# A change to a kernel

A Trainium2 kernel in raw Bass. Each change is traced through the code before it is run; then its result is given, and at the end why.

## The inputs

From the reference program:

~~~python
kernel_name = 'mk_macaron_d1_jaxref_r8_d9ecf7'
~~~

The reference program's inputs, by name, type and shape:

~~~text
L0_attn_x: float32 [4, 1024, 128]
L0_attn_W_qkv: float32 [128, 384]
L0_ffn_wqkv: float32 [2, 128, 1536]
L0_ffn_q_scale: float32 [2, 64]
L0_ffn_k_scale: float32 [2, 64]
L0_ffn_wo: float32 [2, 512, 128]
L0_ffn_ln_g: float32 [2, 128]
L0_ffn_ln_b: float32 [2, 128]
L0_ffn_w1: float32 [2, 128, 682]
L0_ffn_b1: float32 [2, 682]
L0_ffn_w2: float32 [2, 341, 128]
L0_ffn_b2: float32 [2, 128]
~~~

## The kernel

This version passes the check below. Parts that the changes do not touch are left out, as marked.

~~~python
import numpy as np
import concourse.bass as bass
from concourse import mybir
from contextlib import ExitStack
SEQS, N_TOK, D = 4, 1024, 128
P = 128
TILES = N_TOK // P
GROUP = 4
GROUPS = TILES // GROUP
LAYERS = 2
HEADS, HEAD_D, WINDOW = 8, 64, 64
HALF = HEAD_D // 2
INNER = HEADS * HEAD_D
PAIRS = HEADS // 2
HID = int(D * 4 * 2 / 3)
HID_CHUNKS = [(0, 128), (128, 128), (256, HID - 256)]
N_CHUNKS = len(HID_CHUNKS)
B2_ROW = HID - 256
STEPS = 2 * LAYERS * TILES
LN_EPS = 1e-5
NORM2_MIN = 1e-24
MASKED = -1e30
SCORE_SCALE = float(D) ** -0.5
BANKS = 8
PAIR = 2
LOOK = 2
OFFSET = 6
SLOTS = 4
SET_UP = 2 + 4 * LAYERS
ZEROED = 10
def sequence_blocks():
    blocks = []
    for i in range(2):
        groups = range(i * GROUPS, (i + 1) * GROUPS)
        blocks += [[("input_stats", g) for g in groups], [("input_norm", g) for g in groups]]
        first, last = i * LAYERS * TILES, (i + 1) * LAYERS * TILES
        for n in range(first - LOOK, last + 3):
            ff = [n // GROUP - 1 if n % GROUP == k and first < n - k <= last else None for k in range(3)]
            steps = [("transpose_qk", n), ("transpose_probs", n - 1), ("ff_down", ff[2]), ("transpose_x", n + LOOK),
                     ("scores", n), ("ff_stats", ff[1]), ("mix_values", n - 1), ("rope_finish", n + 1),
                     ("probs_finish", n), ("ff_norm", ff[1]), ("project", n + LOOK), ("ff_transpose", ff[1]),
                     ("attend_out", n - 1), ("ff_shift", ff[0]), ("ff_up", ff[1])]
            blocks.append([(stage, m) if m is not None and (stage.startswith("ff_") or first <= m < last) else None
                           for stage, m in steps])
        blocks += [[("pass_out", g)] for g in groups]
        if i == 0:
            blocks += [[("global_stats", 0)], [("global_norm", 0), ("global_stats", 1), ("global_transpose", 0), ("global_project", 0)],
                       [("global_norm", 1), ("global_transpose", 1), ("global_project", 1)]]
            for t in range(TILES + 2):
                steps = [("global_scores", t), ("global_probs", t - 1), ("global_mix", t - 2)]
                blocks.append([(stage, m) if 0 <= m < TILES else None for stage, m in steps])
    return blocks
def stage_order():
    blocks = sequence_blocks()
    order = []
    for i in range(len(blocks) + OFFSET):
        pair = [blocks[i - s * OFFSET] if 0 <= i - s * OFFSET < len(blocks) else [] for s in range(PAIR)]
        for k in range(max(map(len, pair))):
            order += [(block[k][0], s, block[k][1]) for s, block in enumerate(pair) if k < len(block) and block[k]]
    return order
# ... lines 61 to 95 left out
class Sequence:
    def __init__(self, sb, s):
        def own(name, shape):
            return sb(f"{name}{s}", shape, mybir.dt.float32)
        self.s = s
        self.x = own("x", [P, TILES, D])
        self.y = own("y", [P, TILES, D])
        self.hT = own("hT", [P, N_TOK + 1])
        self.v_odd = own("v_odd", [P, SLOTS, INNER])
        self.v_even = own("v_even", [P, SLOTS, INNER])
        self.kT = own("kT", [P, PAIRS, WINDOW + SLOTS * P])
        self.qT = own("qT", [P, PAIRS, P])
        self.squares = own("squares", [P, 2 * INNER])
        self.norm2 = own("norm2", [P, 2 * HEADS])
        self.inv_norm = own("inv_norm", [P, 2 * HEADS])
        self.rope_a = own("rope_a", [P, 2 * INNER])
        self.rope_b = own("rope_b", [P, 2 * INNER])
# ... lines 113 to 119 left out
        self.shifted = own("shifted", [P, TILES, D])
        self.stats = own("stats", [P, GROUP, 6])
        self.mean_var = own("mean_var", [P, 2, GROUP, 2])
        self.var_eps = own("var_eps", [P, 2, GROUP])
        self.rstd = own("rstd", [P, 2, GROUP])
        self.normed = own("normed", [P, GROUP, D])
        self.nT = own("nT", [P, GROUP * P])
        self.g_kT = self.v_odd[:, 0:2, :].rearrange("p a b -> p (a b)")
        self.g_v = self.v_odd[:, 2:4, :].rearrange("p a b -> p (a b)").rearrange("p (t d) -> p t d", d=D)
        self.g_qT = self.v_even[:, 0:2, :].rearrange("p a b -> p (a b)")
# ... lines 130 to 136 left out
    def add_semaphores(self, sem):
        def own(name):
            return sem(f"{name}{self.s}")
        self.x_loaded = own("x_loaded")
        self.hT_ready = own("hT_ready")
        self.squares_ready = own("squares_ready")
        self.norm2_ready = own("norm2_ready")
        self.norm2_clipped = own("norm2_clipped")
# ... lines 145 to 162 left out
        self.eps_added = own("eps_added")
        self.rstd_ready = own("rstd_ready")
        self.normed_ready = own("normed_ready")
        self.nT_ready = own("nT_ready")
        self.ff_added = own("ff_added")
        self.x_updated = own("x_updated")
        self.gqkv_ready = own("gqkv_ready")
# ... lines 170 to 175 left out
        self.g_added = own("g_added")
        self.stored = own("stored")
def build(nc, x_in, out, w):
    fp32, bf16 = mybir.dt.float32, mybir.dt.bfloat16
    ALU, ACT, AX = mybir.AluOpType, mybir.ActivationFunctionType, mybir.AxisListType
    ORDER = stage_order()
    fills = [(what, s, m) for stage, s, m in ORDER for what in stage_banks(stage, m)]
    fill = {f: k for k, f in enumerate(fills)}
    ctx = ExitStack()
    with ctx:
        def sb(name, shape, dt=fp32):
            return ctx.enter_context(nc.sbuf_tensor(name, shape, dt))
        first_sem = []
        def sem(name):
            s = ctx.enter_context(nc.semaphore(name))
            first_sem.append(s)
            return s
        wqkv = sb("wqkv", [P, LAYERS, 3 * INNER])
        wo = sb("wo", [P, LAYERS, PAIRS, D])
        w1 = sb("w1", [P, LAYERS, 2 * HID])
        w2 = sb("w2", [P, LAYERS, N_CHUNKS, D])
        b1 = sb("b1", [P, LAYERS, 2, N_CHUNKS])
        ln_g = sb("ln_g", [P, LAYERS])
        ln_b = sb("ln_b", [P, LAYERS])
        gw = sb("gw", [P, 3 * D])
        ident = sb("ident", [P, P])
        ident16 = sb("ident16", [P, P], bf16)
        mask16 = sb("mask16", [P, 2 * 4 * P + P], bf16)
        window_mask = mask16[:, 0:512]
        first_mask = mask16[:, 512:1024]
        causal_mask = mask16[:, 1024:1152]
        cos_t = sb("cos_t", [P, LAYERS, TILES, 2, HEAD_D])
        sin_t = sb("sin_t", [P, LAYERS, TILES, 2, HEAD_D])
        minus_half = sb("minus_half", [P, 2 * HEADS])
        gate = sb("gate", [P, 2, GROUP * P])
        hid = sb("hid", [P, N_CHUNKS, GROUP * P])
        seqs = [Sequence(sb, s) for s in range(PAIR)]
        q0 = seqs[0]
        cos_raw = q0.v_odd[:, 0:2, :].rearrange("p a b -> p (a b)").rearrange("p (t j d) -> p t j d", t=TILES, j=2)
        sin_raw = q0.v_odd[:, 2:4, :].rearrange("p a b -> p (a b)").rearrange("p (t j d) -> p t j d", t=TILES, j=2)
        mask_f = q0.v_even[:, :, :].rearrange("p a b -> p (a b)")[:, 0:2 * 4 * P + P]
        qk_gain = q0.squares[:, 0:LAYERS * 4 * HEAD_D].rearrange("p (l a b d) -> p l a b d", l=LAYERS, a=2, b=2)
        banks = [ctx.enter_context(nc.psum_tensor(f"bank{i}", [P, 512], fp32)) for i in range(BANKS)]
        loaded = sem("loaded")
        set_up = sem("set_up")
        zeroed = sem("zeroed")
        seq_done = sem("seq_done")
        seq_idle = sem("seq_idle")
        seq_go = sem("seq_go")
        cleared_from = len(first_sem)
        full = [sem(f"full{b}") for b in range(BANKS)]
        gate_ready = sem("gate_ready")
        hid_ready = sem("hid_ready")
        for q in seqs:
            q.add_semaphores(sem)
        cleared = [s.num for s in first_sem[cleared_from:]]
        assert cleared == list(range(cleared[0], cleared[0] + len(cleared)))
        def pass_of(n):
            return n // (LAYERS * TILES)
        def layer_of(n):
            return n // TILES % LAYERS
        ln_no, through_no, ff_no = {}, {}, {}
        for stage, s, m in ORDER:
            if stage in ("input_stats", "ff_stats", "global_stats"):
                ln_no[stage, s, m] = sum(key[1] == s for key in ln_no)
            if stage in ("ff_norm", "global_norm"):
                through_no[stage, s, m] = sum(key[1] == s for key in through_no)
            if stage == "ff_up":
                ff_no[s, m] = len(ff_no)
        ff_stages = [(stage, s, m) for stage, s, m in ORDER if stage in ("ff_up", "ff_down")]
# ... lines 246 to 250 left out
        def read_by(what, s, m):
# ... lines 252 to 256 left out
            if kind in ("Gs", "Gp"):
                return (q.gexp_ready if kind == "Gs" else q.gpT_ready, g_unit[m, c])
            if kind in ("ffT", "GxT"):
                return q.nT_ready, through_no["ff_norm" if kind == "ffT" else "global_norm", s, m] + 1
            return {
                "xT": (q.hT_ready, 2 * m + 2),
                "q": (q.products_ready, 6 * m + 3),
                "k": (q.products_ready, 6 * m + 6),
                "v": (q.v_ready, m + 1),
# ... lines 266 to 277 left out
        def bank(what, q, m):
            return banks[fill[what, q.s, m] % BANKS]
        def take_bank(pe, what, q, m):
            k = fill[what, q.s, m]
            if k >= BANKS:
                pe.wait_ge(*read_by(*fills[k - BANKS]))
            return banks[k % BANKS]
        def filled(ins, what, q, m):
            ins.then_inc(full[fill[what, q.s, m] % BANKS], 1)
        def wait_full(eng, what, q, m):
            k = fill[what, q.s, m]
            eng.wait_ge(full[k % BANKS], k // BANKS + 1)
            return banks[k % BANKS]
        def end_sequence(eng, it):
            eng.sem_inc(seq_done, 1)
            eng.wait_ge(seq_go, it + 1)
        block = ctx.enter_context(nc.Block())
        @block.sync
        def _(sp):
            for dst, src in ((ident[:, :], w["ident"]), (wqkv[:, :, :], w["wqkv"]),
                             (cos_raw[:, :, :, :], w["cos"]), (sin_raw[:, :, :, :], w["sin"]),
                             (qk_gain[:, :, :, :, :], w["qk_gain"]), (mask_f[:, :], w["masks"]),
                             (wo[:, :, :, :], w["wo"]), (w1[:, :, :], w["w1"]),
                             (w2[:, :, :, :], w["w2"]), (b1[:, :, :, :], w["b1"]),
                             (ln_g[:, :], w["ln_g"]), (ln_b[:, :], w["ln_b"]), (gw[:, :], w["gw"])):
                sp.dma_start(dst, src).then_inc(loaded, 16)
            with sp.Fori(0, SEQS // PAIR) as it:
                for q in seqs:
                    sp.dma_start(q.x[:, :, :], x_in[bass.ds(PAIR * it + q.s, 1), :, :].rearrange("s (t p) d -> p (s t) d", p=P)).then_inc(q.x_loaded, 16)
                for stage, s, m in ORDER:
                    q = seqs[s]
                    if stage == "project":
                        slot, slot_before = m % SLOTS, (m - 1) % SLOTS
                        sp.wait_ge(q.v_ready, m + 1)
                        if m >= SLOTS:
                            wait_full(sp, "oT", q, m - SLOTS)
                        if m % TILES > 0:
                            sp.dma_start(q.v_even[0:64, slot, :], q.v_odd[64:128, slot_before, :]).then_inc(q.v_shifted[slot], 16)
                        sp.dma_start(q.v_even[64:128, slot, :], q.v_odd[0:64, slot, :]).then_inc(q.v_shifted[slot], 16)
                    if stage == "ff_shift":
                        g = m % GROUPS
                        a = GROUP * g
                        sp.wait_ge(q.attended, GROUP * (m + 1))
                        up = q.shifted[:, :, 64:128]
                        src = q.y[:, :, 64:128]
                        sp.dma_start(q.shifted[:, a:a + GROUP, 0:64], q.y[:, a:a + GROUP, 0:64]).then_inc(q.y_shifted, 16)
                        sp.dma_start(up[16:128, a:a + GROUP, :], src[15:127, a:a + GROUP, :]).then_inc(q.y_shifted, 16)
                        sp.dma_start(up[1:16, a:a + GROUP, :], src[0:15, a:a + GROUP, :]).then_inc(q.y_shifted, 16)
                        last = min(GROUP, TILES - 1 - a)
                        sp.dma_start(up[0:1, a + 1:a + 1 + last, :], src[127:128, a:a + last, :]).then_inc(q.y_shifted, 16)
                    if stage == "pass_out" and m >= GROUPS:
                        g = m % GROUPS
                        sp.wait_ge(q.x_updated, m + 1)
                        sp.dma_start(out[bass.ds(PAIR * it + s, 1), g * 512:(g + 1) * 512, :].rearrange("s (t p) d -> p (s t) d", p=P),
                                     q.x[:, g * GROUP:(g + 1) * GROUP, :]).then_inc(q.stored, 16)
                for q in seqs:
                    sp.wait_ge(q.stored, 16 * GROUPS)
                sp.wait_ge(seq_done, 4 * it + 4)
                sp.sem_inc(seq_idle, 1)
                sp.sem_clear(range(cleared[0], cleared[-1] + 1))
                sp.sem_inc(seq_go, 1)
        @block.tensor
        def _(pe):
            pe.wait_ge(loaded, 16 * 13)
            pe.wait_ge(zeroed, ZEROED)
            pe.wait_ge(set_up, SET_UP)
            with pe.Fori(0, SEQS // PAIR) as it:
                for stage, s, m in ORDER:
# ... lines 346 to 353 left out
                        b = take_bank(pe, "xT", q, m)
                        filled(pe.transpose(b[:, 0:P], q.y[:, t, :], ident[:, :]), "xT", q, m)
                    if stage == "project":
                        pe.wait_ge(q.hT_ready, 2 * m + 2)
                        for j, what in enumerate("qkv"):
                            b = take_bank(pe, what, q, m)
                            mm = pe.matmul(b[:, :], q.hT[:, t * P:(t + 1) * P], wqkv[:, lay, j * INNER:(j + 1) * INNER],
                                           start=True, stop=True)
                            filled(mm, what, q, m)
                    if stage == "transpose_qk":
                        pe.wait_ge(q.roped_ready, m + 1)
# ... lines 365 to 370 left out
                    if stage == "scores":
                        pe.wait_ge(q.qT_ready, m + 1)
                        pe.wait_ge(q.kT_ready, m + 1)
                        for win in range(2):
                            b = take_bank(pe, f"s{win}", q, m)
                            mask = first_mask if t == 0 and win == 0 else window_mask
                            pe.matmul(b[:, :], ident16[:, :], mask, start=True, stop=True, skip_group_check=True)
                            k0 = m % SLOTS * P + win * WINDOW
                            for c in range(PAIRS):
                                for h in range(2):
                                    r = slice(64 * h, 64 * h + 64)
# ... lines 382 to 417 left out
                    if stage == "ff_transpose":
                        pe.wait_ge(q.normed_ready, ln_no["ff_stats", s, m] + 1)
                        b = take_bank(pe, "ffT", q, m)
                        for i in range(GROUP):
                            mm = pe.transpose(b[:, i * P:(i + 1) * P], q.normed[:, i, :], ident[:, :])
                        filled(mm, "ffT", q, m)
                    if stage == "ff_up":
                        pe.wait_ge(q.nT_ready, through_no["ff_norm", s, m] + 1)
                        for c, (at, size) in enumerate(HID_CHUNKS):
                            for what, base in ((f"gate{c}", HID), (f"lin{c}", 0)):
                                b = take_bank(pe, what, q, m)
                                mm = pe.matmul(b[0:size, :], w1[:, lay, base + at:base + at + size], q.nT[:, :],
                                               start=True, stop=True)
                                filled(mm, what, q, m)
                    if stage == "ff_down":
                        pe.wait_ge(hid_ready, N_CHUNKS * (ff_no[s, m] + 1))
# ... lines 434 to 440 left out
                    if stage == "global_transpose":
                        pe.wait_ge(q.normed_ready, ln_no["global_stats", s, m] + 1)
                        b = take_bank(pe, "GxT", q, m)
                        for i in range(GROUP):
                            mm = pe.transpose(b[:, i * P:(i + 1) * P], q.normed[:, i, :], ident[:, :])
                        filled(mm, "GxT", q, m)
                    if stage == "global_project":
                        pe.wait_ge(q.nT_ready, through_no["global_norm", s, m] + 1)
                        for j, what in enumerate(("Gq", "Gk")):
                            b = take_bank(pe, what, q, m)
                            filled(pe.matmul(b[:, :], gw[:, j * D:(j + 1) * D], q.nT[:, :], start=True, stop=True), what, q, m)
                        b = take_bank(pe, "Gv", q, m)
                        for i in range(GROUP):
                            mm = pe.matmul(b[:, i * P:(i + 1) * P], q.nT[:, i * P:(i + 1) * P], gw[:, 2 * D:3 * D],
                                           start=True, stop=True)
                        filled(mm, "Gv", q, m)
                    if stage == "global_scores":
# ... lines 458 to 482 left out
                end_sequence(pe, it)
        @block.scalar
        def _(act):
            act.wait_ge(loaded, 16 * 13)
            act.wait_ge(zeroed, ZEROED)
            act.wait_ge(set_up, SET_UP)
            with act.Fori(0, SEQS // PAIR) as it:
                for stage, s, m in ORDER:
                    q = seqs[s]
                    t = m % TILES
                    lay = layer_of(m)
                    if stage == "transpose_x":
                        b = wait_full(act, "xT", q, m)
                        act.activation(q.hT[0:64, t * P:(t + 1) * P], b[0:64, 0:P], ACT.Copy).then_inc(q.hT_ready, 1)
                        ins = act.activation(q.hT[64:128, t * P + 1:(t + 1) * P + 1], b[64:128, 0:P], ACT.Copy)
                        ins.then_inc(q.hT_ready, 1)
                    if stage == "project":
                        if m:
                            act.wait_ge(q.norm2_ready, m)
# ... lines 502 to 508 left out
                    if stage == "transpose_qk":
                        b = wait_full(act, "qT", q, m)
                        ins = act.activation(q.qT[:, :, :], b[:, :].rearrange("p (c q) -> p c q", c=PAIRS), ACT.Copy)
                        ins.then_inc(q.qT_ready, 1)
                        b = wait_full(act, "kT", q, m)
                        kT_new = b[:, :].rearrange("p (c k) -> p c k", c=PAIRS)
                        at = WINDOW + m % SLOTS * P
                        ins = act.activation(q.kT[:, :, at:at + P], kT_new, ACT.Copy)
                        if m % SLOTS == SLOTS - 1:
                            ins = act.activation(q.kT[:, :, 0:WINDOW], kT_new[:, :, WINDOW:P], ACT.Copy)
                        ins.then_inc(q.kT_ready, 1)
                    if stage == "scores":
# ... lines 521 to 535 left out
                        lay = m // GROUPS % LAYERS
                    if stage == "ff_transpose":
                        b = wait_full(act, "ffT", q, m)
                        ins = act.activation(q.nT[:, :], b[:, :], ACT.Identity, bias=ln_b[:, lay:lay + 1], scale=ln_g[:, lay:lay + 1])
                        ins.then_inc(q.nT_ready, 1)
                    if stage == "ff_up":
                        for c, (at, size) in enumerate(HID_CHUNKS):
                            b = wait_full(act, f"gate{c}", q, m)
# ... lines 544 to 547 left out
                            ins.then_inc(gate_ready, 1)
                    if stage == "global_transpose":
                        b = wait_full(act, "GxT", q, m)
                        ins = act.activation(q.nT[:, :], b[:, :], ACT.Copy)
                        ins.then_inc(q.nT_ready, 1)
                    if stage == "global_project":
                        a = m * GROUP
                        for what, dst in (("Gq", q.g_qT[:, a * P:a * P + 512]), ("Gk", q.g_kT[:, a * P:a * P + 512]),
# ... lines 556 to 568 left out
                end_sequence(act, it)
        @block.vector
        def _(dve):
            dve.wait_ge(loaded, 16 * 13)
            dve.tensor_copy(ident16[:, :], ident[:, :]).then_inc(set_up, 1)
            dve.tensor_copy(mask16[:, :], mask_f[:, :]).then_inc(set_up, 1)
            for lay in range(LAYERS):
                for raw, table, j in ((cos_raw, cos_t, 0), (sin_raw, sin_t, 1)):
                    for i in range(2):
                        gain = qk_gain[:, lay, j, i, :].unsqueeze(1).to_broadcast([P, TILES, HEAD_D])
                        dve.tensor_tensor(table[:, lay, :, i, :], raw[:, :, i, :], gain, ALU.mult).then_inc(set_up, 1)
            dve.wait_ge(set_up, SET_UP)
            dve.wait_ge(zeroed, ZEROED)
            def token_stats(q, unit, src):
                if unit:
                    dve.wait_ge(q.mean_var_ready, GROUP * unit)
                for i in range(GROUP):
                    dve.bn_stats(q.stats[:, i, :], src[:, i, :]).then_inc(q.stats_ready, 1)
                dve.wait_ge(q.stats_ready, GROUP * (unit + 1))
                for i in range(GROUP):
                    dve.bn_aggr(q.mean_var[:, unit % 2, i, :], q.stats[:, i, :]).then_inc(q.mean_var_ready, 1)
            def normalise(q, unit, src, dst):
                dve.wait_ge(q.rstd_ready, unit + 1)
                for i in range(GROUP):
                    ins = dve.tensor_scalar(dst[:, i, :], src[:, i, :], q.mean_var[:, unit % 2, i, 0:1], q.rstd[:, unit % 2, i:i + 1],
                                            ALU.subtract, ALU.mult)
                ins.then_inc(q.normed_ready, 1)
            with dve.Fori(0, SEQS // PAIR) as it:
                for stage, s, m in ORDER:
# ... lines 598 to 606 left out
                        token_stats(q, ln_no[stage, s, m], q.x[:, a:a + GROUP, :])
                    if stage == "input_norm":
                        normalise(q, ln_no["input_stats", s, m], q.x[:, a:a + GROUP, :], q.y[:, a:a + GROUP, :])
                    if stage == "project":
                        if m:
                            dve.wait_ge(q.roped_ready, m)
                        for j, what in enumerate("qk"):
# ... lines 614 to 659 left out
                        token_stats(q, ln_no[stage, s, m], q.shifted[:, a:a + GROUP, :])
                    if stage in ("ff_norm", "global_norm"):
                        if through_no[stage, s, m]:
                            dve.wait_ge(q.nT_ready, through_no[stage, s, m])
                    if stage == "ff_norm":
                        normalise(q, ln_no["ff_stats", s, m], q.shifted[:, a:a + GROUP, :], q.normed[:, :, :])
                    if stage == "ff_up":
                        lay = m // GROUPS % LAYERS
                        for c, (at, size) in enumerate(HID_CHUNKS):
# ... lines 669 to 690 left out
                        dve.wait_ge(q.x_updated, m + 1)
                        token_stats(q, ln_no[stage, s, m], q.x[:, a:a + GROUP, :])
                    if stage == "global_norm":
                        normalise(q, ln_no["global_stats", s, m], q.x[:, a:a + GROUP, :], q.normed[:, :, :])
                    if stage == "global_scores":
                        for c in range(m // GROUP + 1):
                            b = wait_full(dve, f"Gs{c}", q, m)
# ... lines 698 to 730 left out
        def _(pool):
            pool.wait_ge(set_up, SET_UP)
            parts = [(hid[64:128, N_CHUNKS - 1, :], 1.0),
                     (minus_half[:, :], -0.5)]
            for q in seqs:
                parts += [(q.hT[64:128, 0:1], 0.0),
                          (q.kT[:, :, 0:WINDOW], 0.0),
                          (q.v_even[0:64, 0, :], 0.0),
                          (q.shifted[0:1, 0, 64:128], 0.0)]
            assert len(parts) == ZEROED
            for i, (part, value) in enumerate(parts):
                if i:
                    pool.wait_ge(zeroed, i)
                pool.memset(part, value).then_inc(zeroed, 1)
            pool.wait_ge(zeroed, ZEROED)
            with pool.Fori(0, SEQS // PAIR) as it:
                for stage, s, m in ORDER:
                    q = seqs[s]
                    if stage == "project":
                        pool.wait_ge(q.norm2_ready, m + 1)
                        if m:
                            pool.wait_ge(q.roped_ready, m)
                        pool.tensor_scalar(q.inv_norm[:, :], q.norm2[:, :], NORM2_MIN, None, ALU.max).then_inc(q.norm2_clipped, 1)
                        pool.wait_ge(q.norm2_clipped, m + 1)
                        pool.tensor_tensor(q.inv_norm[:, :], q.inv_norm[:, :], minus_half[:, :], ALU.pow).then_inc(q.inv_norm_ready, 1)
                        pool.wait_ge(q.products_ready, 6 * (m + 1))
                        pool.tensor_tensor(q.rope_a[:, :], q.rope_a[:, :], q.rope_b[:, :], ALU.add).then_inc(q.rope_sum_ready, 1)
                    if stage == "probs_finish":
                        for win in range(2):
                            pool.wait_ge(q.inv_sum_ready, 2 * m + win + 1)
                            p = q.probs[:, win * PAIRS:(win + 1) * PAIRS, :]
                            inv = q.inv_sum[:, win * PAIRS:(win + 1) * PAIRS].unsqueeze(2).to_broadcast([P, PAIRS, P])
                            pool.tensor_tensor(p, p, inv, ALU.mult).then_inc(q.probs_ready, 1)
                    if (stage, s, m) in ln_no:
                        u = ln_no[stage, s, m]
                        pool.wait_ge(q.mean_var_ready, GROUP * (u + 1))
                        pool.tensor_scalar(q.var_eps[:, u % 2, :], q.mean_var[:, u % 2, :, 1], LN_EPS, None, ALU.add).then_inc(q.eps_added, 1)
                        pool.wait_ge(q.eps_added, u + 1)
                        if u >= 2:
                            pool.wait_ge(q.normed_ready, u - 1)
                        pool.tensor_tensor(q.rstd[:, u % 2, :], q.var_eps[:, u % 2, :], minus_half[:, 0:GROUP], ALU.pow).then_inc(q.rstd_ready, 1)
                end_sequence(pool, it)
def kernel(L0_attn_x, L0_attn_W_qkv, L0_ffn_wqkv, L0_ffn_q_scale, L0_ffn_k_scale, L0_ffn_wo, L0_ffn_ln_g,
# ... lines 774 to 781 left out
    base = ((half_idx + f(0.4 * HEAD_D)) / f(1.4 * HEAD_D)).astype(f)
# ... lines 783 to 791 left out
    window = np.where(inside, f(0), f(MASKED))
    first = np.where(inside & (j >= WINDOW), f(0), f(MASKED))
    causal = np.where(j <= np.arange(P)[:, None], f(0), f(MASKED))
    masks = np.concatenate([np.tile(window, (1, 4)), np.tile(first, (1, 4)), causal], axis=1).astype(f)
    def swap(a):
        return np.concatenate([a[:, HALF:], a[:, :HALF]], axis=1)
    qs, ks = np.asarray(L0_ffn_q_scale), np.asarray(L0_ffn_k_scale)
    gain = np.stack([np.stack([qs, ks], axis=1), np.stack([swap(qs), swap(ks)], axis=1)], axis=1)
    b1 = np.asarray(L0_ffn_b1)
    b1_cols = np.zeros((P, LAYERS, 2, N_CHUNKS), f)
    w2 = np.asarray(L0_ffn_w2)
    w2_rows = np.zeros((P, LAYERS, N_CHUNKS, D), f)
    for c, (at, size) in enumerate(HID_CHUNKS):
# ... lines 805 to 808 left out
    arrays = {
        "x": np.asarray(L0_attn_x),
        "wqkv": np.asarray(L0_ffn_wqkv).transpose(1, 0, 2),
        "wo": np.asarray(L0_ffn_wo).reshape(LAYERS, PAIRS, P, D).transpose(2, 0, 1, 3),
        "w1": np.asarray(L0_ffn_w1).transpose(1, 0, 2),
        "w2": w2_rows, "b1": b1_cols,
        "ln_g": np.asarray(L0_ffn_ln_g).T, "ln_b": np.asarray(L0_ffn_ln_b).T,
        "gw": np.asarray(L0_attn_W_qkv),
# ... lines 817 to 821 left out
    aps = {k: nc.dram_tensor(f"in_{k}", a.shape, mybir.dt.float32, kind="ExternalInput").ap() for k, a in arrays.items()}
    out = nc.dram_tensor("out_x", (SEQS, N_TOK, D), mybir.dt.float32, kind="ExternalOutput").ap()
# ... lines 824 to 827 left out
~~~

## The check

Each version is built for the chip and then run in the instruction-level simulator with its race detector on. The run must end, and the outputs must be finite and agree with the reference within bounds. A version can fail by a data race, a semaphore race, a deadlock, NaN or inf, wrong values, a read of memory that it has not written, or a refusal by the build. The simulator fills memory that was never written with NaN and refuses most reads of bytes that still belong to an earlier tile.

## Change 1, to the kernel above

~~~diff
--- before.py
+++ after.py
@@ -26,8 +26,12 @@
 LOOK = 2
 OFFSET = 6
 SLOTS = 4
-SET_UP = 2 + 4 * LAYERS
-ZEROED = 10
+K_SLOTS = 2
+W1_COLS = HID + N_CHUNKS * P
+SET_UP = 2 + 6 * LAYERS
+LOADS = 15
+SPLIT = 2 * LAYERS
+ZEROED = 13
 def sequence_blocks():
     blocks = []
     for i in range(2):
@@ -100,10 +104,11 @@
         self.s = s
         self.x = own("x", [P, TILES, D])
         self.y = own("y", [P, TILES, D])
-        self.hT = own("hT", [P, N_TOK + 1])
+        self.hT_hi = sb(f"hT_hi{s}", [P, K_SLOTS * P + 1], mybir.dt.float32r)
+        self.hT_lo = sb(f"hT_lo{s}", [P, K_SLOTS * P + 1], mybir.dt.float32r)
         self.v_odd = own("v_odd", [P, SLOTS, INNER])
         self.v_even = own("v_even", [P, SLOTS, INNER])
-        self.kT = own("kT", [P, PAIRS, WINDOW + SLOTS * P])
+        self.kT = own("kT", [P, PAIRS, WINDOW + K_SLOTS * P])
         self.qT = own("qT", [P, PAIRS, P])
         self.squares = own("squares", [P, 2 * INNER])
         self.norm2 = own("norm2", [P, 2 * HEADS])
@@ -122,8 +127,6 @@
         self.mean_var = own("mean_var", [P, 2, GROUP, 2])
         self.var_eps = own("var_eps", [P, 2, GROUP])
         self.rstd = own("rstd", [P, 2, GROUP])
-        self.normed = own("normed", [P, GROUP, D])
-        self.nT = own("nT", [P, GROUP * P])
         self.g_kT = self.v_odd[:, 0:2, :].rearrange("p a b -> p (a b)")
         self.g_v = self.v_odd[:, 2:4, :].rearrange("p a b -> p (a b)").rearrange("p (t d) -> p t d", d=D)
         self.g_qT = self.v_even[:, 0:2, :].rearrange("p a b -> p (a b)")
@@ -138,7 +141,8 @@
         def own(name):
             return sem(f"{name}{self.s}")
         self.x_loaded = own("x_loaded")
-        self.hT_ready = own("hT_ready")
+        self.hT_hi_ready = own("hT_hi_ready")
+        self.hT_lo_ready = own("hT_lo_ready")
         self.squares_ready = own("squares_ready")
         self.norm2_ready = own("norm2_ready")
         self.norm2_clipped = own("norm2_clipped")
@@ -163,7 +167,6 @@
         self.eps_added = own("eps_added")
         self.rstd_ready = own("rstd_ready")
         self.normed_ready = own("normed_ready")
-        self.nT_ready = own("nT_ready")
         self.ff_added = own("ff_added")
         self.x_updated = own("x_updated")
         self.gqkv_ready = own("gqkv_ready")
@@ -176,7 +179,7 @@
         self.g_added = own("g_added")
         self.stored = own("stored")
 def build(nc, x_in, out, w):
-    fp32, bf16 = mybir.dt.float32, mybir.dt.bfloat16
+    fp32, fp32r, bf16 = mybir.dt.float32, mybir.dt.float32r, mybir.dt.bfloat16
     ALU, ACT, AX = mybir.AluOpType, mybir.ActivationFunctionType, mybir.AxisListType
     ORDER = stage_order()
     fills = [(what, s, m) for stage, s, m in ORDER for what in stage_banks(stage, m)]
@@ -190,9 +193,11 @@
             s = ctx.enter_context(nc.semaphore(name))
             first_sem.append(s)
             return s
-        wqkv = sb("wqkv", [P, LAYERS, 3 * INNER])
+        wqkv_hi = sb("wqkv_hi", [P, LAYERS, 3 * INNER], fp32r)
+        wqkv_lo = sb("wqkv_lo", [P, LAYERS, 3 * INNER], fp32r)
         wo = sb("wo", [P, LAYERS, PAIRS, D])
-        w1 = sb("w1", [P, LAYERS, 2 * HID])
+        w1_hi = sb("w1_hi", [P, LAYERS, W1_COLS], fp32r)
+        w1_lo = sb("w1_lo", [P, LAYERS, W1_COLS], fp32r)
         w2 = sb("w2", [P, LAYERS, N_CHUNKS, D])
         b1 = sb("b1", [P, LAYERS, 2, N_CHUNKS])
         ln_g = sb("ln_g", [P, LAYERS])
@@ -200,30 +205,40 @@
         gw = sb("gw", [P, 3 * D])
         ident = sb("ident", [P, P])
         ident16 = sb("ident16", [P, P], bf16)
-        mask16 = sb("mask16", [P, 2 * 4 * P + P], bf16)
-        window_mask = mask16[:, 0:512]
-        first_mask = mask16[:, 512:1024]
-        causal_mask = mask16[:, 1024:1152]
+        mask16 = sb("mask16", [P, 3 * P], bf16)
+        window_mask = mask16[:, 0:P].unsqueeze(1).to_broadcast([P, PAIRS, P])
+        first_mask = mask16[:, P:2 * P].unsqueeze(1).to_broadcast([P, PAIRS, P])
+        causal_mask = mask16[:, 2 * P:3 * P]
         cos_t = sb("cos_t", [P, LAYERS, TILES, 2, HEAD_D])
         sin_t = sb("sin_t", [P, LAYERS, TILES, 2, HEAD_D])
         minus_half = sb("minus_half", [P, 2 * HEADS])
+        zero_col = sb("zero_col", [P, 1])
+        normed = sb("normed", [P, GROUP, D])
+        nT = sb("nT", [P, GROUP * P])
+        nT_hi = sb("nT_hi", [P, GROUP * P], fp32r)
+        nT_lo = sb("nT_lo", [P, GROUP * P], fp32r)
         gate = sb("gate", [P, 2, GROUP * P])
         hid = sb("hid", [P, N_CHUNKS, GROUP * P])
         seqs = [Sequence(sb, s) for s in range(PAIR)]
-        q0 = seqs[0]
+        q0, q1 = seqs
+        wqkv_raw = [v[:, :, :].rearrange("p a b -> p (a b)")[:, 0:3 * INNER] for v in (q1.v_odd, q1.v_even)]
+        w1_raw = [v[:, 0:W1_COLS] for v in (q1.rope_a, q1.rope_b)]
         cos_raw = q0.v_odd[:, 0:2, :].rearrange("p a b -> p (a b)").rearrange("p (t j d) -> p t j d", t=TILES, j=2)
         sin_raw = q0.v_odd[:, 2:4, :].rearrange("p a b -> p (a b)").rearrange("p (t j d) -> p t j d", t=TILES, j=2)
-        mask_f = q0.v_even[:, :, :].rearrange("p a b -> p (a b)")[:, 0:2 * 4 * P + P]
+        mask_f = q0.v_even[:, :, :].rearrange("p a b -> p (a b)")[:, 0:3 * P]
         qk_gain = q0.squares[:, 0:LAYERS * 4 * HEAD_D].rearrange("p (l a b d) -> p l a b d", l=LAYERS, a=2, b=2)
         banks = [ctx.enter_context(nc.psum_tensor(f"bank{i}", [P, 512], fp32)) for i in range(BANKS)]
         loaded = sem("loaded")
         set_up = sem("set_up")
+        rounded = sem("rounded")
         zeroed = sem("zeroed")
         seq_done = sem("seq_done")
         seq_idle = sem("seq_idle")
         seq_go = sem("seq_go")
         cleared_from = len(first_sem)
         full = [sem(f"full{b}") for b in range(BANKS)]
+        nT_ready = sem("nT_ready")
+        nT_lo_ready = sem("nT_lo_ready")
         gate_ready = sem("gate_ready")
         hid_ready = sem("hid_ready")
         for q in seqs:
@@ -239,7 +254,7 @@
             if stage in ("input_stats", "ff_stats", "global_stats"):
                 ln_no[stage, s, m] = sum(key[1] == s for key in ln_no)
             if stage in ("ff_norm", "global_norm"):
-                through_no[stage, s, m] = sum(key[1] == s for key in through_no)
+                through_no[stage, s, m] = len(through_no)
             if stage == "ff_up":
                 ff_no[s, m] = len(ff_no)
         ff_stages = [(stage, s, m) for stage, s, m in ORDER if stage in ("ff_up", "ff_down")]
@@ -257,9 +272,9 @@
             if kind in ("Gs", "Gp"):
                 return (q.gexp_ready if kind == "Gs" else q.gpT_ready, g_unit[m, c])
             if kind in ("ffT", "GxT"):
-                return q.nT_ready, through_no["ff_norm" if kind == "ffT" else "global_norm", s, m] + 1
+                return nT_ready, through_no["ff_norm" if kind == "ffT" else "global_norm", s, m] + 1
             return {
-                "xT": (q.hT_ready, 2 * m + 2),
+                "xT": (q.hT_lo_ready, 2 * m + 2),
                 "q": (q.products_ready, 6 * m + 3),
                 "k": (q.products_ready, 6 * m + 6),
                 "v": (q.v_ready, m + 1),
@@ -294,10 +309,10 @@
         block = ctx.enter_context(nc.Block())
         @block.sync
         def _(sp):
-            for dst, src in ((ident[:, :], w["ident"]), (wqkv[:, :, :], w["wqkv"]),
+            for dst, src in ((ident[:, :], w["ident"]), (wqkv_raw[0], w["wqkv"][:, 0, :]), (wqkv_raw[1], w["wqkv"][:, 1, :]),
                              (cos_raw[:, :, :, :], w["cos"]), (sin_raw[:, :, :, :], w["sin"]),
                              (qk_gain[:, :, :, :, :], w["qk_gain"]), (mask_f[:, :], w["masks"]),
-                             (wo[:, :, :, :], w["wo"]), (w1[:, :, :], w["w1"]),
+                             (wo[:, :, :, :], w["wo"]), (w1_raw[0], w["w1"][:, 0, :]), (w1_raw[1], w["w1"][:, 1, :]),
                              (w2[:, :, :, :], w["w2"]), (b1[:, :, :, :], w["b1"]),
                              (ln_g[:, :], w["ln_g"]), (ln_b[:, :], w["ln_b"]), (gw[:, :], w["gw"])):
                 sp.dma_start(dst, src).then_inc(loaded, 16)
@@ -338,7 +353,7 @@
                 sp.sem_inc(seq_go, 1)
         @block.tensor
         def _(pe):
-            pe.wait_ge(loaded, 16 * 13)
+            pe.wait_ge(loaded, 16 * LOADS)
             pe.wait_ge(zeroed, ZEROED)
             pe.wait_ge(set_up, SET_UP)
             with pe.Fori(0, SEQS // PAIR) as it:
@@ -354,11 +369,15 @@
                         b = take_bank(pe, "xT", q, m)
                         filled(pe.transpose(b[:, 0:P], q.y[:, t, :], ident[:, :]), "xT", q, m)
                     if stage == "project":
-                        pe.wait_ge(q.hT_ready, 2 * m + 2)
+                        pe.wait_ge(q.hT_hi_ready, 2 * m + 2)
+                        pe.wait_ge(q.hT_lo_ready, 2 * m + 2)
+                        cols = slice(m % K_SLOTS * P, (m % K_SLOTS + 1) * P)
                         for j, what in enumerate("qkv"):
                             b = take_bank(pe, what, q, m)
-                            mm = pe.matmul(b[:, :], q.hT[:, t * P:(t + 1) * P], wqkv[:, lay, j * INNER:(j + 1) * INNER],
-                                           start=True, stop=True)
+                            out_cols = slice(j * INNER, (j + 1) * INNER)
+                            pe.matmul(b[:, :], q.hT_hi[:, cols], wqkv_lo[:, lay, out_cols], start=True, stop=False)
+                            pe.matmul(b[:, :], q.hT_lo[:, cols], wqkv_hi[:, lay, out_cols], start=False, stop=False)
+                            mm = pe.matmul(b[:, :], q.hT_hi[:, cols], wqkv_hi[:, lay, out_cols], start=False, stop=True)
                             filled(mm, what, q, m)
                     if stage == "transpose_qk":
                         pe.wait_ge(q.roped_ready, m + 1)
@@ -374,8 +393,8 @@
                         for win in range(2):
                             b = take_bank(pe, f"s{win}", q, m)
                             mask = first_mask if t == 0 and win == 0 else window_mask
-                            pe.matmul(b[:, :], ident16[:, :], mask, start=True, stop=True, skip_group_check=True)
-                            k0 = m % SLOTS * P + win * WINDOW
+                            pe.matmul(b[:, :].rearrange("p (c k) -> p c k", c=PAIRS), ident16[:, :], mask, start=True, stop=True, skip_group_check=True)
+                            k0 = m % K_SLOTS * P + win * WINDOW
                             for c in range(PAIRS):
                                 for h in range(2):
                                     r = slice(64 * h, 64 * h + 64)
@@ -419,15 +438,18 @@
                         pe.wait_ge(q.normed_ready, ln_no["ff_stats", s, m] + 1)
                         b = take_bank(pe, "ffT", q, m)
                         for i in range(GROUP):
-                            mm = pe.transpose(b[:, i * P:(i + 1) * P], q.normed[:, i, :], ident[:, :])
+                            mm = pe.transpose(b[:, i * P:(i + 1) * P], normed[:, i, :], ident[:, :])
                         filled(mm, "ffT", q, m)
                     if stage == "ff_up":
-                        pe.wait_ge(q.nT_ready, through_no["ff_norm", s, m] + 1)
+                        pe.wait_ge(nT_ready, through_no["ff_norm", s, m] + 1)
+                        pe.wait_ge(nT_lo_ready, ff_no[s, m] + 1)
                         for c, (at, size) in enumerate(HID_CHUNKS):
                             for what, base in ((f"gate{c}", HID), (f"lin{c}", 0)):
                                 b = take_bank(pe, what, q, m)
-                                mm = pe.matmul(b[0:size, :], w1[:, lay, base + at:base + at + size], q.nT[:, :],
-                                               start=True, stop=True)
+                                cols = slice(base + at, base + at + P)
+                                pe.matmul(b[:, :], w1_lo[:, lay, cols], nT_hi[:, :], start=True, stop=False)
+                                pe.matmul(b[:, :], w1_hi[:, lay, cols], nT_lo[:, :], start=False, stop=False)
+                                mm = pe.matmul(b[:, :], w1_hi[:, lay, cols], nT_hi[:, :], start=False, stop=True)
                                 filled(mm, what, q, m)
                     if stage == "ff_down":
                         pe.wait_ge(hid_ready, N_CHUNKS * (ff_no[s, m] + 1))
@@ -442,16 +464,16 @@
                         pe.wait_ge(q.normed_ready, ln_no["global_stats", s, m] + 1)
                         b = take_bank(pe, "GxT", q, m)
                         for i in range(GROUP):
-                            mm = pe.transpose(b[:, i * P:(i + 1) * P], q.normed[:, i, :], ident[:, :])
+                            mm = pe.transpose(b[:, i * P:(i + 1) * P], normed[:, i, :], ident[:, :])
                         filled(mm, "GxT", q, m)
                     if stage == "global_project":
-                        pe.wait_ge(q.nT_ready, through_no["global_norm", s, m] + 1)
+                        pe.wait_ge(nT_ready, through_no["global_norm", s, m] + 1)
                         for j, what in enumerate(("Gq", "Gk")):
                             b = take_bank(pe, what, q, m)
-                            filled(pe.matmul(b[:, :], gw[:, j * D:(j + 1) * D], q.nT[:, :], start=True, stop=True), what, q, m)
+                            filled(pe.matmul(b[:, :], gw[:, j * D:(j + 1) * D], nT[:, :], start=True, stop=True), what, q, m)
                         b = take_bank(pe, "Gv", q, m)
                         for i in range(GROUP):
-                            mm = pe.matmul(b[:, i * P:(i + 1) * P], q.nT[:, i * P:(i + 1) * P], gw[:, 2 * D:3 * D],
+                            mm = pe.matmul(b[:, i * P:(i + 1) * P], nT[:, i * P:(i + 1) * P], gw[:, 2 * D:3 * D],
                                            start=True, stop=True)
                         filled(mm, "Gv", q, m)
                     if stage == "global_scores":
@@ -483,7 +505,11 @@
                 end_sequence(pe, it)
         @block.scalar
         def _(act):
-            act.wait_ge(loaded, 16 * 13)
+            act.wait_ge(loaded, 16 * LOADS)
+            for lay in range(LAYERS):
+                act.activation(wqkv_hi[:, lay, :], wqkv_raw[lay], ACT.Copy).then_inc(rounded, 1)
+            for lay in range(LAYERS):
+                act.activation(w1_hi[:, lay, :], w1_raw[lay], ACT.Copy).then_inc(rounded, 1)
             act.wait_ge(zeroed, ZEROED)
             act.wait_ge(set_up, SET_UP)
             with act.Fori(0, SEQS // PAIR) as it:
@@ -493,9 +519,13 @@
                     lay = layer_of(m)
                     if stage == "transpose_x":
                         b = wait_full(act, "xT", q, m)
-                        act.activation(q.hT[0:64, t * P:(t + 1) * P], b[0:64, 0:P], ACT.Copy).then_inc(q.hT_ready, 1)
-                        ins = act.activation(q.hT[64:128, t * P + 1:(t + 1) * P + 1], b[64:128, 0:P], ACT.Copy)
-                        ins.then_inc(q.hT_ready, 1)
+                        at = m % K_SLOTS * P
+                        act.activation(q.hT_hi[0:64, at:at + P], b[0:64, 0:P], ACT.Copy).then_inc(q.hT_hi_ready, 1)
+                        ins = act.activation(q.hT_hi[64:128, at + 1:at + P + 1], b[64:128, 0:P], ACT.Copy)
+                        if m % K_SLOTS == K_SLOTS - 1:
+                            before = b[64:128, P - 1:P] if t < TILES - 1 else zero_col[64:128, :]
+                            ins = act.activation(q.hT_hi[64:128, 0:1], before, ACT.Copy)
+                        ins.then_inc(q.hT_hi_ready, 1)
                     if stage == "project":
                         if m:
                             act.wait_ge(q.norm2_ready, m)
@@ -512,9 +542,9 @@
                         ins.then_inc(q.qT_ready, 1)
                         b = wait_full(act, "kT", q, m)
                         kT_new = b[:, :].rearrange("p (c k) -> p c k", c=PAIRS)
-                        at = WINDOW + m % SLOTS * P
+                        at = WINDOW + m % K_SLOTS * P
                         ins = act.activation(q.kT[:, :, at:at + P], kT_new, ACT.Copy)
-                        if m % SLOTS == SLOTS - 1:
+                        if m % K_SLOTS == K_SLOTS - 1:
                             ins = act.activation(q.kT[:, :, 0:WINDOW], kT_new[:, :, WINDOW:P], ACT.Copy)
                         ins.then_inc(q.kT_ready, 1)
                     if stage == "scores":
@@ -536,8 +566,9 @@
                         lay = m // GROUPS % LAYERS
                     if stage == "ff_transpose":
                         b = wait_full(act, "ffT", q, m)
-                        ins = act.activation(q.nT[:, :], b[:, :], ACT.Identity, bias=ln_b[:, lay:lay + 1], scale=ln_g[:, lay:lay + 1])
-                        ins.then_inc(q.nT_ready, 1)
+                        act.activation(nT_hi[:, :], b[:, :], ACT.Identity, bias=ln_b[:, lay:lay + 1], scale=ln_g[:, lay:lay + 1])
+                        ins = act.activation(nT[:, :], b[:, :], ACT.Identity, bias=ln_b[:, lay:lay + 1], scale=ln_g[:, lay:lay + 1])
+                        ins.then_inc(nT_ready, 1)
                     if stage == "ff_up":
                         for c, (at, size) in enumerate(HID_CHUNKS):
                             b = wait_full(act, f"gate{c}", q, m)
@@ -548,8 +579,8 @@
                             ins.then_inc(gate_ready, 1)
                     if stage == "global_transpose":
                         b = wait_full(act, "GxT", q, m)
-                        ins = act.activation(q.nT[:, :], b[:, :], ACT.Copy)
-                        ins.then_inc(q.nT_ready, 1)
+                        ins = act.activation(nT[:, :], b[:, :], ACT.Copy)
+                        ins.then_inc(nT_ready, 1)
                     if stage == "global_project":
                         a = m * GROUP
                         for what, dst in (("Gq", q.g_qT[:, a * P:a * P + 512]), ("Gk", q.g_kT[:, a * P:a * P + 512]),
@@ -569,7 +600,7 @@
                 end_sequence(act, it)
         @block.vector
         def _(dve):
-            dve.wait_ge(loaded, 16 * 13)
+            dve.wait_ge(loaded, 16 * LOADS)
             dve.tensor_copy(ident16[:, :], ident[:, :]).then_inc(set_up, 1)
             dve.tensor_copy(mask16[:, :], mask_f[:, :]).then_inc(set_up, 1)
             for lay in range(LAYERS):
@@ -577,6 +608,10 @@
                     for i in range(2):
                         gain = qk_gain[:, lay, j, i, :].unsqueeze(1).to_broadcast([P, TILES, HEAD_D])
                         dve.tensor_tensor(table[:, lay, :, i, :], raw[:, :, i, :], gain, ALU.mult).then_inc(set_up, 1)
+            for i, (lo, raw, hi) in enumerate([(wqkv_lo, wqkv_raw, wqkv_hi), (w1_lo, w1_raw, w1_hi)]):
+                for lay in range(LAYERS):
+                    dve.wait_ge(rounded, i * LAYERS + lay + 1)
+                    dve.tensor_tensor(lo[:, lay, :], raw[lay], hi[:, lay, :].bitcast(fp32), ALU.subtract).then_inc(set_up, 1)
             dve.wait_ge(set_up, SET_UP)
             dve.wait_ge(zeroed, ZEROED)
             def token_stats(q, unit, src):
@@ -607,6 +642,18 @@
                         token_stats(q, ln_no[stage, s, m], q.x[:, a:a + GROUP, :])
                     if stage == "input_norm":
                         normalise(q, ln_no["input_stats", s, m], q.x[:, a:a + GROUP, :], q.y[:, a:a + GROUP, :])
+                    if stage == "transpose_x":
+                        b = bank("xT", q, m)
+                        at = m % K_SLOTS * P
+                        dve.wait_ge(q.hT_hi_ready, 2 * m + 2)
+                        dve.tensor_tensor(q.hT_lo[0:64, at:at + P], b[0:64, 0:P], q.hT_hi[0:64, at:at + P].bitcast(fp32),
+                                          ALU.subtract).then_inc(q.hT_lo_ready, 1)
+                        if m % K_SLOTS == K_SLOTS - 1:
+                            before = b[64:128, P - 1:P] if t < TILES - 1 else zero_col[64:128, :]
+                            dve.tensor_tensor(q.hT_lo[64:128, 0:1], before, q.hT_hi[64:128, 0:1].bitcast(fp32), ALU.subtract)
+                        ins = dve.tensor_tensor(q.hT_lo[64:128, at + 1:at + P + 1], b[64:128, 0:P],
+                                                q.hT_hi[64:128, at + 1:at + P + 1].bitcast(fp32), ALU.subtract)
+                        ins.then_inc(q.hT_lo_ready, 1)
                     if stage == "project":
                         if m:
                             dve.wait_ge(q.roped_ready, m)
@@ -660,9 +707,12 @@
                         token_stats(q, ln_no[stage, s, m], q.shifted[:, a:a + GROUP, :])
                     if stage in ("ff_norm", "global_norm"):
                         if through_no[stage, s, m]:
-                            dve.wait_ge(q.nT_ready, through_no[stage, s, m])
+                            dve.wait_ge(nT_ready, through_no[stage, s, m])
                     if stage == "ff_norm":
-                        normalise(q, ln_no["ff_stats", s, m], q.shifted[:, a:a + GROUP, :], q.normed[:, :, :])
+                        normalise(q, ln_no["ff_stats", s, m], q.shifted[:, a:a + GROUP, :], normed[:, :, :])
+                    if stage == "ff_transpose":
+                        dve.wait_ge(nT_ready, through_no["ff_norm", s, m] + 1)
+                        dve.tensor_tensor(nT_lo[:, :], nT[:, :], nT_hi[:, :].bitcast(fp32), ALU.subtract).then_inc(nT_lo_ready, 1)
                     if stage == "ff_up":
                         lay = m // GROUPS % LAYERS
                         for c, (at, size) in enumerate(HID_CHUNKS):
@@ -691,7 +741,7 @@
                         dve.wait_ge(q.x_updated, m + 1)
                         token_stats(q, ln_no[stage, s, m], q.x[:, a:a + GROUP, :])
                     if stage == "global_norm":
-                        normalise(q, ln_no["global_stats", s, m], q.x[:, a:a + GROUP, :], q.normed[:, :, :])
+                        normalise(q, ln_no["global_stats", s, m], q.x[:, a:a + GROUP, :], normed[:, :, :])
                     if stage == "global_scores":
                         for c in range(m // GROUP + 1):
                             b = wait_full(dve, f"Gs{c}", q, m)
@@ -731,9 +781,10 @@
         def _(pool):
             pool.wait_ge(set_up, SET_UP)
             parts = [(hid[64:128, N_CHUNKS - 1, :], 1.0),
-                     (minus_half[:, :], -0.5)]
+                     (minus_half[:, :], -0.5), (zero_col[:, :], 0.0)]
             for q in seqs:
-                parts += [(q.hT[64:128, 0:1], 0.0),
+                parts += [(q.hT_hi[64:128, 0:1], 0.0),
+                          (q.hT_lo[64:128, 0:1], 0.0),
                           (q.kT[:, :, 0:WINDOW], 0.0),
                           (q.v_even[0:64, 0, :], 0.0),
                           (q.shifted[0:1, 0, 64:128], 0.0)]
@@ -792,12 +843,14 @@
     window = np.where(inside, f(0), f(MASKED))
     first = np.where(inside & (j >= WINDOW), f(0), f(MASKED))
     causal = np.where(j <= np.arange(P)[:, None], f(0), f(MASKED))
-    masks = np.concatenate([np.tile(window, (1, 4)), np.tile(first, (1, 4)), causal], axis=1).astype(f)
+    masks = np.concatenate([window, first, causal], axis=1).astype(f)
     def swap(a):
         return np.concatenate([a[:, HALF:], a[:, :HALF]], axis=1)
     qs, ks = np.asarray(L0_ffn_q_scale), np.asarray(L0_ffn_k_scale)
     gain = np.stack([np.stack([qs, ks], axis=1), np.stack([swap(qs), swap(ks)], axis=1)], axis=1)
     b1 = np.asarray(L0_ffn_b1)
+    w1_cols = np.zeros((P, LAYERS, W1_COLS), f)
+    w1_cols[:, :, :2 * HID] = np.asarray(L0_ffn_w1).transpose(1, 0, 2)
     b1_cols = np.zeros((P, LAYERS, 2, N_CHUNKS), f)
     w2 = np.asarray(L0_ffn_w2)
     w2_rows = np.zeros((P, LAYERS, N_CHUNKS, D), f)
@@ -810,7 +863,7 @@
         "x": np.asarray(L0_attn_x),
         "wqkv": np.asarray(L0_ffn_wqkv).transpose(1, 0, 2),
         "wo": np.asarray(L0_ffn_wo).reshape(LAYERS, PAIRS, P, D).transpose(2, 0, 1, 3),
-        "w1": np.asarray(L0_ffn_w1).transpose(1, 0, 2),
+        "w1": w1_cols,
         "w2": w2_rows, "b1": b1_cols,
         "ln_g": np.asarray(L0_ffn_ln_g).T, "ln_b": np.asarray(L0_ffn_ln_b).T,
         "gw": np.asarray(L0_attn_W_qkv),
~~~

### Trace

1. Hunks in order.
   - Constants: `K_SLOTS = 2`, `W1_COLS`, `SET_UP`, `LOADS`, `ZEROED`.
   - `hT` becomes `hT_hi`/`hT_lo`, both fp32r with 2 slots. `kT` shrinks to 2 slots.
   - `normed` and `nT` become shared by both sequences. `nT_hi`/`nT_lo` are added.
   - Semaphores: `hT_hi_ready`, `hT_lo_ready`, a shared `nT_ready`, `nT_lo_ready`, `rounded`.
   - `wqkv` and `w1` become hi/lo pairs, with raw loads staged in q1's `v_odd`, `v_even`, `rope_a`, `rope_b`.
   - Masks shrink to 384 columns and are broadcast.
   - `through_no` is counted over both sequences. `xT` is released by `hT_lo_ready`.
   - PE: three fp32r matmuls replace one in `project` and `ff_up`.
   - ACT: rounds the weights, `hT_hi` and `nT_hi`. DVE: subtracts to form the lo parts. Pool: extra memsets.
   - Host: `w1_cols`, short masks.

2. Set-up counts. The DMA list has 13 entries plus two extra from the splits, so 15 = `LOADS`. `set_up` gets 2 copies, 2·2·2 = 8 tables and 4 subtractions, so 14 = `2 + 6 * LAYERS`. The memset parts are 3 + 2·5 = 13 = `ZEROED`. DVE waits on `rounded` for 1, 2, 3, 4, and ACT gives exactly four in that order. ACT increments them before `act.wait_ge(zeroed, ZEROED)`, so there is no cycle ACT→Pool→DVE→ACT.

3. Staging overlap. Does `(q.v_even[0:64, 0, :], 0.0)` for q1 destroy `wqkv_raw[1]`? Pool first waits `set_up` 14, which follows every DVE subtraction. Each subtraction follows its ACT reading of the same raw through `rounded`. q0 holds cos, sin, masks and gains, and q1 holds weights, so the staged areas are disjoint: 1536 of 2048 columns, and 725 of 1024. Closed.

4. `w1` ranges. HID = 341 and W1_COLS = 341 + 384 = 725. The last gate chunk is 341 + 256 .. +128 = 597..725, in bounds and zero-padded by the host. The last lin chunk is 256..384, so rows 85..127 hold gate columns, finite. Readers of `gate2`/`lin2` are left out. The old code wrote only `b[0:size, :]`, so rows past 85 were not its data.

5. Space. Growth: 12288 (wqkv) + 6144 (w1) + 4096 (nT hi/lo) + 4 = 22532. Shrinkage: 8192 (kT) + 4088 (hT) + 4096 (normed, nT) + 1536 (mask16) = 17912. The net is +4620 bytes per partition. The printed tensors sum to about 81364 shared plus 2·50536, which is 182436, against about 212992 usable. The tensors of lines 113 to 119 are left out, so the total cannot be formed. 30 KiB remains for them.

6. `hT` slots. m=0: ACT writes lower 0..127 and upper 1..128, and upper column 0 is Pool's zero. `project` reads 0..127. m=1: lower 128..255, upper 129..256, then column 0 from `b[64:128, P-1:P]`. `project` reads 128..255, and upper 128 came from m=0. m=2 then reads column 0 from m=1. At m=7, t=7, so column 0 becomes zero for m=8. At m=31 likewise, so the second trip starts with zero. Correct values.

7. Can ACT overwrite a slot still being read? PE runs `transpose_x` of m after `project` of m-1 (step 4 of one block, after step 11 of the block before). The Trainium skill's TensorE page states that matmuls start and complete in program order. `full` for `xT` m therefore means that `project` m-1 and m-2 have finished. Column 0 is last read by `project` m-1 when m is odd. Closed by `wait_full(act, "xT", q, m)`.

8. Does DVE read `hT_hi` while ACT rewrites it? DVE at m (even) reads upper 1..128. ACT at m+1 writes 129..256 and column 0, which is disjoint. At odd m, DVE reads 129..256 and column 0, and ACT at m+1 writes upper 1..128. At m+2, PE has passed `pe.wait_ge(q.hT_lo_ready, 2 * (m+1) + 2)` in `project` m+1, which follows DVE's work at m. Closed.

9. The uncounted middle ACT write at odd m: `ins` is reassigned to the column-0 copy. ACT's queue is strict FIFO by the skill, and DVE also waits for the full 2m+2. The same holds for the DVE column-0 subtraction ahead of the counted one. `xT`'s bank is refilled only after `hT_lo_ready` 2m+2, which follows both ACT and DVE reads, so no two engines meet in that bank. DVE's missing direct wait on `full` is supplied through ACT.

10. DVE operands. At t=7, `zero_col[64:128, :]` and `hT_hi[64:128, 0:1]` are both SBUF at partition 64, the same quadrant. Elsewhere there is one PSUM input and one SBUF input. `zero_col` is memset before `zeroed` 13. These are legal.

11. `kT` slots. Slot 0 reads 0..127 and 64..191; slot 1 reads 128..255 and 192..319. The width is 320. At odd m ACT also writes 0..63 for the next even m. `scores` m-1 precedes `transpose_qk` m on PE, so `full` for `kT` m covers its readers. Even m overwrites 64..191 after `scores` m-1, whose window needed 128..191. Closed.

12. Masks: 4·128 output columns as (c k) against a broadcast of 128 columns give the earlier tiled values. `causal_mask` is 256..384 of 384.

13. Shared `normed`/`nT`: does the order of `through_no` (norm stages) match the order of ACT increments (transpose stages)? In pass 0, n sits at block n+4, and sequence 1 runs 6 blocks later. `ff_norm` needs n%4 == 1, and sequence 1 then has n%4 == 3 when sequence 0 has 1, so they never share a block pair. In pass 1 the index is n+26, with the same offset between the sequences. Sequence 0's `global_norm` 0 and 1 fall at i = 26 and 27. At i = 27 sequence 1 has n = 17 and `ff_norm` at k = 9, but the global steps finish at k = 0..2. Sequence 1's globals at 32 and 33 meet only `global_scores`, `global_probs` and `global_mix` of sequence 0. The orders match, and `ff_no` too.

14. Overwrites of the shared buffers. `normed`: DVE waits `nT_ready` for all earlier units, so PE has transposed. `nT`, `nT_hi`: ACT waits `full` of ffT, behind earlier `ff_up` or `global_project` on PE. DVE's reading of the former `nT` precedes its own `ff_norm` that feeds ffT. `nT_lo`: DVE waits the new `nT_ready`, hence PE's earlier `ff_up`. All close.

15. Deadlock? DVE's new waits in `transpose_x` and `ff_transpose` meet increments by ACT in the same stage, from PE in the same stage. Earlier stages come first on every engine. DVE does not hold back anything that those need, as far as the printed waits show.

16. Clearing. `nT_ready` and `nT_lo_ready` lie after `cleared_from`, and `rounded` before it and is used once. PE waits on the last value of each lo semaphore before its `seq_done`.

17. fp32r legality. Both operands of each new matmul are fp32r, with 128 rows, 128 stationary columns and 512 moving columns, one bank. start/stop flags are True/False, False/False, False/True, with only one group in the bank. The lo parts restore the rounding, leaving only lo·lo out, so values stay close. Whether left-out lines still name `q.hT` or rely on the old `kT` width cannot be seen.

18. Forecast: no fault was found. The riskiest new access is the two-slot `hT_hi` overwrite with its carried column 0, closed by `wait_full(act, "xT", q, m)` behind in-order PE. Residual doubt lies in space and in the builder's fp32r rules. A pass is expected.

Verdict before the run: it passes the check (chance of passing: 79 in 100).

### Result

The version was refused by the build.

~~~text
AssertionError: memset: ap has dtype dt.float32r, which MEMSET cannot write (the compiler back end fails NEFF generation with NCC_IXCG864, an ISA check); memset a float32 bitcast of the access pattern instead, ap.bitcast(dt.float32), which fills it with the constant's float32 bits (a float32r matmul truncates the low 12 mantissa bits of whatever the tile holds)
  line 877, in kernel: build(nc, aps["x"], out, aps)
  line 780, in build: @block.gpsimd
  line 795, in _: pool.memset(part, value).then_inc(zeroed, 1)
~~~

## Trying a fix

The message says that `MEMSET` cannot write an access pattern of `dt.float32r` and asks for a float32 bitcast. Line 795 is `pool.memset(part, value)`, which takes each entry of `parts` as it stands. Change 1 declares `hT_hi` and `hT_lo` as `mybir.dt.float32r` and puts `q.hT_hi[64:128, 0:1]` and `q.hT_lo[64:128, 0:1]` into `parts`, in place of the float32 `q.hT[64:128, 0:1]`. The first three entries, `hid`, `minus_half` and `zero_col`, are float32, so the fourth entry is the first refused, and the fifth would be next. The other three entries of each sequence are float32. A repair can give the memset a float32 view of the same bytes while the tiles keep their dtype for the matmuls. The two entries are the place: a value of 0.0 has no mantissa bits to round.

~~~diff
--- before.py
+++ after.py
@@ -784,6 +784,6 @@
                      (minus_half[:, :], -0.5), (zero_col[:, :], 0.0)]
             for q in seqs:
-                parts += [(q.hT_hi[64:128, 0:1], 0.0),
-                          (q.hT_lo[64:128, 0:1], 0.0),
+                parts += [(q.hT_hi[64:128, 0:1].bitcast(fp32), 0.0),
+                          (q.hT_lo[64:128, 0:1].bitcast(fp32), 0.0),
                           (q.kT[:, :, 0:WINDOW], 0.0),
                           (q.v_even[0:64, 0, :], 0.0),
~~~

Both entries keep their bytes and their value, and `parts` still has 13 entries, so `ZEROED` holds and the same memsets run as float32. The refused dtype is gone from every printed memset. The refusal came while the Pool block was being built, after the other engines' blocks, so their instructions were accepted at that point. What remains is a later check: a rule on who may write float32r operands, a race, or a value bound. Chance of passing: 77 in 100.

The patched version passed the check.

The run confirms that the two float32 views were all this build needed; the patched version was checked in the simulator and not run on a chip. The patch cures the fault for the check: the memset writes the same bytes with the same value in a dtype that the build accepts. It gives up nothing of the change and adds no wait. No other printed memset writes a float32r tile.

## Why change 1 failed

The rule that decides the case comes from the build's message: a memset may not write an access pattern of dtype float32r, though it may write a float32 bitcast of it. Before the change, `hT` was made by `own`, which fixes `mybir.dt.float32`, so the memset of its column 0 was legal. The value 0.0 has all bits zero, so truncation on a matmul's read loses nothing.

On a chip. The build refuses this version, so no program exists and nothing reaches a chip.

The trace in hindsight. Step 2 counted "The memset parts are 3 + 2·5 = 13" without looking at the dtype of any part, and step 3 treated the memsets only as possible overwrites. Step 6 relied on "upper column 0 is Pool's zero" without testing whether Pool may write it. Step 17 confined its fp32r legality to the matmuls; step 18 did leave doubt on "the builder's fp32r rules", but tied it to no line, and its forecast of a pass was wrong. The printed code gave a weak cue: the vector reads of `hT_hi` are written with `.bitcast(fp32)`, while the two memset parts are bare. The vector and scalar writes of float32r tiles are bare too, and the build accepts them, so in this kernel a bare view is a fault only in the memset.

Step 10's "Elsewhere there is one PSUM input and one SBUF input" holds within `transpose_x` only. The weight and `nT_lo` subtractions read two SBUF inputs, both starting at partition 0, so they are legal too.

The doubt of step 5 about space is settled by the run, since the patched version was built. Its net of +4620 bytes holds.

To carry over. When a change gives a tile dtype float32r, check for every instruction that writes it, set-up memsets included, that it may write that dtype, and not only the matmuls that read it; a memset there needs a float32 bitcast.
